# A change to a kernel

A Trainium2 kernel in raw Bass. Each change is traced through the code before it is run; then its result is given, and at the end why.

## The inputs

From the reference program:

~~~python
kernel_name = 'mk_gnn_resnorm_d4_gnn_r16_982e66'
~~~

The reference program's inputs, by name, type and shape:

~~~text
x: float32 [3125, 128]
src: int32 [103125]
dst: int32 [103125]
edge_type_3: int32 [103125]
L0_gnn_W: float32 [3, 128, 128]
L0_gnn_a_src: float32 [3, 128]
L0_gnn_a_dst: float32 [3, 128]
L0_gnn_b: float32 [3, 128]
L1_gnn_g_in: float32 [128]
L1_gnn_be_in: float32 [128]
L1_gnn_w1: float32 [128, 256]
L1_gnn_b1: float32 [256]
L1_gnn_g1: float32 [256]
L1_gnn_be1: float32 [256]
L1_gnn_w2: float32 [256, 128]
L1_gnn_b2: float32 [128]
L1_gnn_g2: float32 [128]
L1_gnn_be2: float32 [128]
L2_gnn_W: float32 [3, 128, 128]
L2_gnn_att_src: float32 [3, 4, 32]
L2_gnn_att_dst: float32 [3, 4, 32]
L2_gnn_bias: float32 [3, 128]
L2_gnn_rel_w: float32 [3]
L3_gnn_wq: float32 [128, 128]
L3_gnn_bq: float32 [128]
L3_gnn_wk: float32 [128, 128]
L3_gnn_bk: float32 [128]
L3_gnn_wv: float32 [128, 128]
L3_gnn_bv: float32 [128]
L3_gnn_wo: float32 [128, 128]
L3_gnn_bo: float32 [128]
L3_gnn_w1: float32 [128, 512]
L3_gnn_b1: float32 [512]
L3_gnn_w2: float32 [512, 128]
L3_gnn_b2: float32 [128]
L3_gnn_g1: float32 [128]
L3_gnn_be1: float32 [128]
L3_gnn_g2: float32 [128]
L3_gnn_be2: float32 [128]
~~~

## The kernel

This version passes the check below. Parts that the changes do not touch are left out, as marked.

~~~python
from contextlib import ExitStack
import concourse.bass as bass
from concourse import mybir
F32 = mybir.dt.float32
F16 = mybir.dt.float16
BF16 = mybir.dt.bfloat16
I32 = mybir.dt.int32
U32 = mybir.dt.uint32
ALU = mybir.AluOpType
ACT = mybir.ActivationFunctionType
AX = mybir.AxisListType
N = 3125
P = 125
NB = N // P
D = 128
PAD = 128
ROWS = 128
# ... lines 18 to 21 left out
DG = 5
# ... lines 23 to 28 left out
WIN = 2
STAGES = 3
EPS = 1e-5
ROUND = 12582912.0
class Chain:
    def __init__(self, eng, sem, base=0):
        self.eng, self.sem, self.n, self.base = eng, sem, 0, base
    def __call__(self, ins):
        self.n += 1
        ins.then_inc(self.sem, 1)
        self.eng.wait_ge(self.sem, self.base + self.n)
# ... lines 40 to 47 left out
def prepare(nc, K, S):
# ... lines 49 to 51 left out
    with ExitStack() as ctx:
        sb = lambda name, shape, dt: ctx.enter_context(nc.sbuf_tensor(name, shape, dt))
# ... lines 54 to 67 left out
        rows = sb("rows_of", [P, DG], U32)
# ... lines 69 to 76 left out
        wt = sb("wt", [D, 6, D], F32)
# ... lines 78 to 85 left out
        with nc.Block() as block:
# ... lines 87 to 134 left out
            def _(v):
# ... lines 136 to 208 left out
                for j in range(DG):
                    v.wait_ge(turned, 2 * WIN * (j + 1))
                    got = K.ps[0:P, j, 0:2 * WIN * P].rearrange("p (w k g) -> p w k g", w=WIN, k=2)
# ... lines 212 to 216 left out
            def _(act):
                act.wait_ge(made, 1)
                for tile in (K.stage[:].rearrange("p a r h d -> p (a r h d)"), K.total[:].rearrange("p a h d -> p (a h d)")):
                    tile = tile.rearrange("p (n w) -> p n w", w=320)
                    act.activation(tile, K.zeros[:, 0:320].unsqueeze(1).to_broadcast([ROWS, tile.shape[1], 320]), ACT.Copy)
                act.wait_ge(relw_ready, 1)
                act.activation(K.relw[:, 3:6], K.relw[:, 0:3], ACT.Exp).then_inc(relw_exp, 1)
# ... lines 224 to 250 left out
def count_edges(nc, K, S):
# ... lines 252 to 256 left out
    with ExitStack() as ctx:
        sb = lambda name, shape, dt: ctx.enter_context(nc.sbuf_tensor(name, shape, dt))
# ... lines 259 to 262 left out
        (hot, counted, taken, summed, stored, diag, wide_hot, wide_used, moved) = (
            S("count_" + n) for n in ("hot", "counted", "taken", "summed", "stored", "diag",
                                      "wide_hot", "wide_used", "moved"))
        with nc.Block() as block:
            @block.gpsimd
            def _(pool):
                with pool.Fori(0, NB) as i:
                    pool.wait_ge(moved, 5 * i + 7)
                    for own in [stage[0:P, bass.ds(i % STAGES, 1), r, bass.ds(i, 1), 0:P] for r in range(R)] + \
                            [total[0:P, bass.ds(i % 2, 1), bass.ds(i, 1), 0:P]]:
                        own = own.rearrange("p a h d -> p (a h) d")
                        pool.tensor_tensor(own, own, K.ident16[0:P, 0:P].unsqueeze(1), ALU.add).then_inc(diag, 1)
            @block.vector
            def _(v):
                wide = v.value_load(K.wide[0:1, 0:1], min_val=0, max_val=1)
# ... lines 278 to 305 left out
            def _(pe):
# ... lines 307 to 318 left out
                wide = pe.value_load(K.wide[0:1, 0:1], min_val=0, max_val=1)
# ... lines 320 to 331 left out
                with pe.Else():
                    pe.sem_inc(wide_used, 1)
                    def five_groups(i):
                        for s in range(OHS):
                            pe.wait_ge(taken, i * OHS + s + 1)
# ... lines 337 to 353 left out
            def _(act):
                act.sem_inc(taken, OHS)
# ... lines 356 to 366 left out
                with act.Fori(0, NB) as i:
                    act.wait_ge(stored, 64 * i + 64)
                    for b in range(P // DG):
                        act.wait_ge(counted, i * (P // DG) + b + 1 + OHS)
                        dst = stage[0:P, bass.ds(i % STAGES, 1), :, :, DG * b:DG * (b + 1)]
                        act.activation(dst.rearrange("p a r h d -> p (a r h) d"),
                                       K.ps[0:P, b % OHS, 0:GW].rearrange("p (x d) -> p x d", d=DG),
                                       ACT.Copy).then_inc(taken, 1)
# ... lines 375 to 378 left out
            def _(sp):
                sp.sem_inc(stored, 64 * STAGES)
                with sp.Fori(0, NB) as i:
                    sp.wait_ge(diag, 4 * i + 4)
                    sp.wait_ge(stored, 64 * i + 64 * STAGES)
                    for r in range(R):
                        sp.dma_start(K.counts[r, :, bass.ds(i, 1)].rearrange("p a h d -> p (a h d)"),
                                     stage[:, bass.ds(i % STAGES, 1), r].rearrange("p a h d -> p (a h d)")).then_inc(stored, 16)
                    sp.dma_start(K.counts_all[:, bass.ds(i, 1)].rearrange("p a h d -> p (a h d)"),
                                 total[:, bass.ds(i % 2, 1)].rearrange("p a h d -> p (a h d)")).then_inc(stored, 16)
                sp.wait_ge(stored, 64 * NB + 64 * STAGES)
@phase
def turn_to_columns(nc, K, S, tag, src, dst):
    turned = S(tag + "_turned")
    with nc.Block() as block:
        @block.tensor
        def _(pe):
            for k in range(NB):
                pe.transpose(K.ps[:, k // 4, (k % 4) * P:(k % 4 + 1) * P], src[0:P, k, 0:D],
                             K.ident[0:P, 0:P]).then_inc(turned, 1)
        def move(eng, bank):
            eng.wait_ge(turned, min(4 * bank + 4, NB))
            w = min(4 * P, N - 4 * P * bank)
            out, got = dst[:, 4 * P * bank:4 * P * bank + w], K.ps[:, bank, 0:w]
            return out, got
        @block.vector
        def _(v):
            for bank in range(0, 7, 2):
                out, got = move(v, bank)
                v.tensor_copy(out, got)
        @block.scalar
        def _(act):
# ... lines 411 to 436 stand in the diff
        sb = lambda name, shape, dt: ctx.enter_context(nc.sbuf_tensor(tag + name, shape, dt))
        st = sb("st", [D, 7, 6], F32)
        mv = sb("mv", [D, 2], F32)
        sc = sb("sc", [D, 2], F32)
        own, rstd, turned, filled_v, filled_a = (S(tag + "_" + n) for n in
                                                 ("own", "rstd", "turned", "filledv", "filleda"))
        with nc.Block() as block:
            def bank(eng, m):
                eng.wait_ge(turned, min(4 * m + 4, NB))
                w = min(500, N - 500 * m)
                return z[:, 500 * m:500 * m + w], K.ps[:, m, 0:w]
            if rows is not None:
                @block.tensor
                def _(pe):
                    for k in range(NB):
                        pe.transpose(K.ps[:, k // 4, (k % 4) * P:(k % 4 + 1) * P], rows[0:P, k, 0:D],
                                     K.ident[0:P, 0:P]).then_inc(turned, 1)
            @block.vector
            def _(v):
                link = Chain(v, own)
                for m in range(7):
                    if rows is not None and m % 2 == 0:
                        dst, got = bank(v, m)
                        v.tensor_scalar(dst, got, 1.0 if bias is None else bias, None,
                                        ALU.mult if bias is None else ALU.add).then_inc(filled_v, 1)
# ... lines 462 to 480 left out
            def _(act):
                if rows is not None:
                    for m in range(1, 7, 2):
                        dst, got = bank(act, m)
                        act.activation(dst, got, ACT.Identity, bias=0.0 if bias is None else bias).then_inc(filled_a, 1)
                act.wait_ge(own, 3)
                act.activation(mv[:, 1:2], mv[:, 1:2], ACT.Sqrt).then_inc(rstd, 1)
                act.wait_ge(own, 5 + (g is not None) + (b is not None))
                act.activation(out[:, 1700:N], z[:, 1700:N], ACT.Relu if relu else ACT.Identity,
                               bias=sc[:, 1:2], scale=sc[:, 0:1])
@phase
def rows_norm(nc, K, S, tag, x, cols=None, dst=None, store=None):
    PIECES = ((0, 12), (12, 20), (20, NB))
    by_act = lambda k: k < 16 or k == 24
    with ExitStack() as ctx:
        sb = lambda name, shape, dt: ctx.enter_context(nc.sbuf_tensor(tag + name, shape, dt))
# ... lines 497 to 499 left out
        summed, own, known, rstd, scaled, by_a, by_v, turned, stored = (S(tag + "_" + n) for n in (
# ... lines 501 to 504 left out
        with nc.Block() as block:
# ... lines 506 to 523 left out
            def _(v):
# ... lines 525 to 536 left out
                def scale(p):
# ... lines 538 to 557 left out
            def _(act):
                for p, (k0, k1) in enumerate(PIECES):
# ... lines 560 to 562 left out
                    for k in range(k0, k1):
                        if by_act(k):
                            act.activation(x[:, k], read(k), ACT.Identity, bias=shift[:, k:k + 1],
                                           scale=mv[:, k, 1:2]).then_inc(by_a, 1)
# ... lines 567 to 571 left out
            if store is not None:
                @block.sync
                def _(sp):
                    rows = store.rearrange("(b p) f -> p b f", p=P)
                    for k0, k1 in PIECES:
                        sp.wait_ge(by_a, done_a(k1))
                        sp.wait_ge(by_v, k1 - done_a(k1))
                        for h in (slice(0, 112), slice(112, P)):
                            sp.dma_start(rows[h, k0:k1], x[h, k0:k1]).then_inc(stored, 16)
                    sp.wait_ge(stored, 32 * len(PIECES))
class Scores:
    def __init__(self, sb, S, H, F, hx, rooms):
        self.H, self.F, self.W, self.sign, self.hx = H, F, D + 2 * H, 1.0 if H == 1 else -1.0, hx
        self.rooms = rooms
        self.val = sb("val", [P, rooms, 5, H, 2, F], F32)
        self.gmax = sb("gmax", [P, 2, H + 1], F32)
        self.piece = sb("piece", [P, 5], F32)
# ... lines 589 to 597 left out
        self.parts = self.mv[:, :, 0:4 * H * F].rearrange("p b (h c f) -> p b h c f", h=H, c=2)
# ... lines 599 to 628 left out
    def high(self, act, q):
        s = slice(5 * q, 5 * q + 5)
        act.wait_ge(self.vals_ready, 4 * q + 4)
        act.activation(self.parts[:, s, :, 0], self.val[:, q % self.rooms].rearrange("p b h a f -> p b h (a f)"),
                       ACT.Copy).then_inc(self.part, 1)
    def factors(self, v, link):
        H, F, FH, hx, u, val, thr, gmax = self.H, self.F, D // self.H, self.hx, self.u, self.val, self.thr, self.gmax
        for q in range(5):
            v.wait_ge(self.projv, 5 * q + 5)
            ins = v.tensor_reduce(self.piece[:, q:q + 1], hx[:, 5 * q:5 * q + 5, 0:D], AX.XY, ALU.max,
                                  apply_absolute_value=True)
# ... lines 640 to 663 left out
        val = self.val[:, q % self.rooms]
# ... lines 665 to 671 left out
    def low(self, v, q):
        s = slice(5 * q, 5 * q + 5)
        v.wait_ge(self.part, q + 1)
        v.tensor_tensor(self.parts[:, s, :, 1], self.val[:, q % self.rooms].rearrange("p b h a f -> p b h (a f)"),
                        self.parts[:, s, :, 0], ALU.subtract).then_inc(self.ready, 1)
@phase
def layer_one(nc, K, S, tag, k, counts, z, degree=False):
    F, AHEAD = D + 2, 3
    VALUES_AFTER, LOW_AFTER = {1: 2, 6: 3, 11: 4}, {3: 1, 8: 2, 13: 3, 18: 4}
    HIGH_AFTER = {1: 1, 3: 2, 7: 3, 12: 4}
    with ExitStack() as ctx:
        sb = lambda name, shape, dt: ctx.enter_context(nc.sbuf_tensor(tag + name, shape, dt))
        hx = sb("hx", [P, NB, D + 8], F32)
        Q = Scores(sb, lambda n: S(tag + "_" + n), 1, F, hx, 5)
        ad = sb("ad", [P, NB, PAD], F32)
        ct = sb("ct", [ROWS, 5, 5, 5, PAD], F16)
# ... lines 688 to 692 left out
        landed = [S(f"{tag}_landed{c}") for c in range(5)]
        (padded, mready, turns, below, masked, used, full, half, drained, root) = (S(tag + "_" + n) for n in (
            "padded", "mready", "turns", "below", "masked", "used", "full", "half", "drained", "root"))
# ... lines 696 to 700 left out
        with nc.Block() as block:
            @block.gpsimd
            def _(pool):
                pool.memset(ad[:, :, P:PAD], 0.0).then_inc(padded, 1)
                pool.wait_ge(Q.mx, 2)
                pool.partition_all_reduce(Q.gmax[:, 1], Q.gmax[:, 0], P, bass.bass_isa.ReduceOp.max).then_inc(Q.mxr, 1)
            @block.sync
            def _(sp):
                for c in range(5):
                    sp.dma_start(ct[:, c], counts[:, 0:5, 5 * c:5 * c + 5]).then_inc(landed[c], 16)
                with sp.Fori(1, 5) as g:
                    first = sp.snap(5 * g)
                    ready_first(sp, first)
                    for c in range(5):
                        sp.wait_ge(used, 25 * g + 5 * c + 5)
                        sp.dma_start(ct[:, c], counts[:, bass.ds(first, 5), 5 * c:5 * c + 5]).then_inc(landed[c], 16)
# ... lines 717 to 822 left out
            def _(pe):
                Q.project(pe, K, k, P, K.wext[:, k, D + 1:D + 2].to_broadcast([D, P]))
                pe.sem_inc(used, 25)
                def turn(g, first):
# ... lines 827 to 851 left out
def layer_heads(nc, K, S, tag, k, counts, r):
    H, F, AHEAD = 4, 33, 3
# ... lines 854 to 856 left out
    with ExitStack() as ctx:
        sb = lambda name, shape, dt: ctx.enter_context(nc.sbuf_tensor(tag + name, shape, dt))
        hx = sb("hx", [P, NB, D + 8], F32)
        num = hx[:].rearrange("p b f -> p (b f)")[:, 0:NB * HF].rearrange("p (b h f) -> p b h f", b=NB, h=H)
        Q = Scores(sb, lambda n: S(tag + "_" + n), H, F, hx, 2)
        ct = sb("ct", [ROWS, 5, 5, 5, PAD], F16)
# ... lines 863 to 868 left out
        landed = [S(f"{tag}_landed{c}") for c in range(5)]
        (padded, adst, ad_landed, masked, used, full, scaled, drained, mready, turns) = (
            S(tag + "_" + n) for n in ("padded", "adst", "ad_landed", "masked", "used", "full", "scaled", "drained",
                                       "mready", "turns"))
        with nc.Block() as block:
            @block.gpsimd
            def _(pool):
                pool.memset(adr[:, :, P:PAD], 0.0).then_inc(padded, 1)
                pool.wait_ge(Q.mx, 2)
                pool.partition_all_reduce(Q.gmax[:, 1], Q.gmax[:, 0], P, bass.bass_isa.ReduceOp.max).then_inc(Q.mxr, 1)
            @block.sync
            def _(sp):
# ... lines 881 to 890 left out
                with sp.Fori(1, 5) as g:
                    slot, first = sp.snap(g % 2), sp.snap(5 * g)
                    made, had = sp.snap(25 * g + 1), sp.snap(16 * g + 16)
# ... lines 894 to 903 left out
            def _(act):
                def turn(g, first=False):
                    act.wait_ge(ad_landed, 16 * g + 32)
                    for s in range(NB):
                        act.wait_ge(masked, 25 * g + s + 1)
                        act.sem_inc(turns, 1)
                        for n, h in enumerate(by_act(s)):
                            act.activation(msk[:, s % 5, n], ad[:, bass.ds(g % 2, 1), h]
                                           .rearrange("p a (b d) -> p (a b) d", d=PAD),
                                           ACT.Sigmoid, bias=Q.thr[:, 1, s, h:h + 1],
                                           scale=-STEEP).then_inc(mready, 1)
                        if first and s < 2:
                            Q.high(act, s + 3)
                Q.move_and_exp(act, K, adr)
                for q in range(3):
                    Q.high(act, q)
                turn(0, True)
                with act.Fori(1, 5) as g:
                    turn(g)
            @block.vector
            def _(v):
# ... lines 925 to 940 left out
                def low(q):
                    s = slice(5 * q, 5 * q + 5)
                    Q.low(v, q)
                    for p in range(2):
                        if p == 1:
                            v.wait_ge(Q.ready, 3 * q + 1)
                        v.tensor_scalar(Q.mv[:, s, (4 + p) * HF:(5 + p) * HF].rearrange("p b (h f) -> p b h f", h=H),
                                        Q.parts[:, s, :, p].rearrange("p b h (a f) -> p b h a f", a=2)[:, :, :, 1],
                                        -1.0, None, ALU.mult).then_inc(Q.ready, 1)
# ... lines 950 to 966 left out
                if r == 0:
                    bias = K.rows[0:P, 0:D]
# ... lines 969 to 1006 left out
            def _(pe):
                Q.project(pe, K, k, H, K.wext[:, k, D + H:D + 2 * H])
                pe.sem_inc(used, 25)
                def turn(g, first):
                    for s in range(NB):
                        if s % 5 == 0:
                            pe.wait_ge(landed[s // 5], 16 * g + 16)
                            if first:
                                pe.wait_ge(Q.ready, 3 * (s // 5) + 3)
                        pe.wait_ge(masked, 25 * g + s + 6)
                        vs = Q.mv[:, s]
                        for b in range(5):
                            if s == 0:
                                if first:
                                    pe.wait_ge(Q.adt, b + 1)
                                pe.wait_ge(drained, 5 * g + b + 1)
# ... lines 1023 to 1029 left out
                            for p in range(2):
                                ins = pe.matmul(K.ps[:, b, 0:2 * HF].rearrange("p (h a f) -> p h a f", h=H, a=2)[:, :, 1],
                                                ct[0:P, s // 5, b, s % 5],
                                                vs[:, (4 + p) * HF:(5 + p) * HF].rearrange("p (h f) -> p h f", h=H),
                                                start=False, stop=False, skip_group_check=True)
                            if s == NB - 1 and b < 4:
                                ins.then_inc(full, 1)
                        ins.then_inc(used, 1)
# ... lines 1038 to 1126 stand in the diff
    EXP_AT = 18
    LINKS = 6
    with ExitStack() as ctx:
        sb = lambda name, shape, dt: ctx.enter_context(nc.sbuf_tensor(tag + name, shape, dt))
        cT = sb("cT", [128, 5, 5, PAD], F16)
        cnt = sb("cnt", [P, 5], F32)
        kl = sb("kl", [P, 5, D], F32)
        pr = sb("pr", [P, 2, H * H * DH], F32)
        s = sb("s", [P, 5, H, H], F32)
# ... lines 1136 to 1155 stand in the diff
                            if j == 0:
                                pe.wait_ge(landed[g], 16 * c + 16)
                            pe.wait_ge(moved, 25 * c + (n - 3 if n >= 3 else -1) + 26)
                            for b in range(5):
                                ins = pe.transpose(T16[:, 5 + n % 3, b * PAD:b * PAD + P], ct[0:P, g, b, j],
                                                   K.ident16[0:P, 0:P])
                            ins.then_inc(turned, 1)
                        if n >= LAG:
# ... lines 1164 to 1169 stand in the diff
                                for p in range(2):
                                    ins = pe.matmul(K.ps[:, j, 0:W], cT[0:P, t % 5, b], parts[:, 5 * g + b, p],
# ... lines 1172 to 1177 stand in the diff
                    act.wait_ge(turned, 25 * c + n + 26)
                    act.wait_ge(used, 25 * c + n + 1)
                    act.activation(cT[:, n % 5, :, 0:P], T16[:, 5 + n % 3, 0:5 * PAD]
                                   .rearrange("p (b s) -> p b s", s=PAD)[:, :, 0:P], ACT.Copy).then_inc(moved, 1)
                def exponentials(c):
                    act.wait_ge(centred, c + 1)
                    act.activation(s[:], s[:], ACT.Exp).then_inc(exped, 1)
# ... lines 1185 to 1190 stand in the diff
                        move(c + 1, n)
                    exponentials(c)
                    for n in range(EXP_AT, 25):
                        move(c + 1, n)
                exponentials(4)
# ... lines 1196 to 1201 stand in the diff
                    link = Chain(v, own, LINKS * c)
                    heads = lambda first, b: qkv[:, bass.ds(5 * c + b, 1), first:first + D] \
                        .rearrange("p a (h d) -> p (a h) d", h=H)
                    v.wait_ge(used, 25 * c + 30)
                    for b in range(5):
                        v.tensor_scalar(cnt[:, b:b + 1], K.ps[0:P, b, D:W], -1.0, 1.0, ALU.add, ALU.max)
                        v.scalar_tensor_tensor(kl[:, b], K.ps[0:P, b, 0:D], span,
                                               qkv[:, bass.ds(5 * c + b, 1), D:2 * D].rearrange("p a f -> p (a f)"),
                                               ALU.mult, ALU.subtract).then_inc(drained, 1)
                    v.wait_ge(drained, 5 * c + 10)
                    link(v.reciprocal(cnt[:], cnt[:]))
                    link(v.tensor_tensor(kl[:], kl[:], cnt[:].unsqueeze(2).to_broadcast([P, 5, D]), ALU.mult))
                    for b in range(6):
                        if b < 5:
                            v.wait_ge(red, 10 * c + b + 1)
                            v.tensor_tensor(pr[:, b % 2].rearrange("p (h g d) -> p h g d", h=H, g=H),
                                            heads(0, b).unsqueeze(2).to_broadcast([P, H, H, DH]),
                                            kl[:, b].rearrange("p (g d) -> p g d", g=H).unsqueeze(1)
                                            .to_broadcast([P, H, H, DH]), ALU.mult).then_inc(mult, 1)
                        if b > 0:
                            v.wait_ge(mult, 10 * c + b)
                            v.tensor_reduce(s[:, b - 1], pr[:, (b - 1) % 2].rearrange("p (h g d) -> p h g d", h=H, g=H),
                                            AX.X, ALU.add).then_inc(red, 1)
                    v.wait_ge(red, 10 * c + 5 + 2)
                    link(v.tensor_reduce(m[:], s[:], AX.X, ALU.max))
                    v.tensor_tensor(s[:], s[:], m[:].unsqueeze(3).to_broadcast([P, 5, H, H]),
                                    ALU.subtract).then_inc(centred, 1)
# ... lines 1229 to 1232 left out
                    for b in range(6):
                        if b < 5:
                            v.wait_ge(red, 10 * c + b + 6)
                            v.tensor_tensor(pr[:, b % 2].rearrange("p (h d g) -> p h d g", h=H, d=DH),
# ... lines 1237 to 1239 left out
                                            .to_broadcast([P, H, DH, H]), ALU.mult).then_inc(mult, 1)
                        if b > 0:
                            v.wait_ge(mult, 10 * c + 5 + b)
                            v.tensor_reduce(att[:, bass.ds(5 * c + b - 1, 1)].rearrange("p a (h d) -> p (a h) d", h=H),
                                            pr[:, (b - 1) % 2].rearrange("p (h d g) -> p h d g", h=H, d=DH),
                                            AX.X, ALU.add).then_inc(red, 1)
                    assert link.n == LINKS
@phase
def linear_columns(nc, K, S, tag, outs):
    done, taken_a, taken_v = S(tag + "_done"), S(tag + "_takena"), S(tag + "_takenv")
    steps = [(o, m) for o in outs for m in range(7)]
    on_act = [o[3] is not None or (o[4] is None and m % 2 == 1) for o, m in steps]
    with nc.Block() as block:
        @block.tensor
        def _(pe):
            for n, ((dst, terms, bias, func, add), m) in enumerate(steps):
                if n >= 8:
                    a = on_act[n - 8]
                    pe.wait_ge(taken_a if a else taken_v, sum(x == a for x in on_act[:n - 7]))
                w = min(500, N - 500 * m)
                for i, (wt, src) in enumerate(terms):
                    ins = pe.matmul(K.ps[:, n % 8, 0:w], wt, src[:, 500 * m:500 * m + w], start=(i == 0),
                                    stop=(i == len(terms) - 1))
                ins.then_inc(done, 1)
        @block.scalar
        def _(act):
            for n, ((dst, terms, bias, func, add), m) in enumerate(steps):
                if on_act[n]:
                    w = min(500, N - 500 * m)
                    act.wait_ge(done, n + 1)
                    act.activation(dst[:, 500 * m:500 * m + w], K.ps[:, n % 8, 0:w], func or ACT.Identity,
                                   bias=bias).then_inc(taken_a, 1)
        @block.vector
        def _(v):
            for n, ((dst, terms, bias, func, add), m) in enumerate(steps):
                if not on_act[n]:
                    w = min(500, N - 500 * m)
                    s = slice(500 * m, 500 * m + w)
                    v.wait_ge(done, n + 1)
                    if add is None:
                        v.tensor_scalar(dst[:, s], K.ps[:, n % 8, 0:w], bias, None, ALU.add).then_inc(taken_v, 1)
# ... lines 1281 to 1307 stand in the diff
COLS = [("a", 6), ("att", 6), ("b0", 3), ("g_in", 1), ("be_in", 1), ("b1", 2), ("g1", 2), ("be1", 2), ("b2", 1),
        ("g2", 1), ("be2", 1), ("bo", 1), ("fb1", 4), ("fb2", 1), ("fg1", 1), ("fbe1", 1), ("fg2", 1), ("fbe2", 1)]
COL, NCOL = {}, 0
for _name, _n in COLS:
    COL[_name] = NCOL
    NCOL += _n
ROW_RELW = 3 * D
ROW_QKV = 3 * D + 3
NROW = ROW_QKV + 3 * D
class Names:
    pass
def build(nc, args, out):
    K = Names()
    K.src_in, K.dst_in, K.typ_in = (args[n] for n in ("src", "dst", "typ"))
    K.x_in, K.w_in, K.cols_in, K.rows_in = (args[n] for n in ("x_in", "w_in", "cols_in", "rows_in"))
    K.w1_in, K.w2_in, K.wq_in, K.wk_in = (args[n] for n in ("w1_in", "w2_in", "wq_in", "wk_in"))
    K.wv_in, K.wo_in, K.fw1_in, K.fw2_in = (args[n] for n in ("wv_in", "wo_in", "fw1_in", "fw2_in"))
    with ExitStack() as ctx:
        sb = lambda name, shape, dt: ctx.enter_context(nc.sbuf_tensor(name, shape, dt))
        S = lambda name: ctx.enter_context(nc.semaphore(name))
        col = lambda name, i=0: K.cols[:, COL[name] + i:COL[name] + i + 1]
        K.ps = ctx.enter_context(nc.psum_tensor("ps", [128, 8, 512], F32))
        K.counts = nc.dram_tensor("counts", [R, ROWS, NB, NB, PAD], F16)
        K.counts_all = nc.dram_tensor("counts_all", [ROWS, NB, NB, PAD], F16)
        K.edge_keys = nc.dram_tensor("edge_keys", [2 * E], F32)
        K.ad_rows = nc.dram_tensor("ad_rows", [4, NB, PAD], F32)
        K.x = sb("x", [P, NB, D], F32)
        K.zT = sb("zT", [D, N], F32)
        K.wext = sb("wext", [D, 6, D + 8], F32)
        K.cols = sb("cols", [D, NCOL], F32)
        K.rows = sb("rows", [128, NROW], F32)
        K.relw = sb("relw", [128, 6], F32)
        K.w1 = sb("w1", [D, 2, D], F32)
        K.w2 = sb("w2", [D, 2, D], F32)
        K.wqkv = sb("wqkv", [D, 3 * D], F32)
        K.wo = sb("wo", [D, D], F32)
        K.fw1 = sb("fw1", [D, 4, D], F32)
        K.fw2 = sb("fw2", [D, 4, D], F32)
        K.ident = sb("ident", [128, 128], F32)
        K.ident16 = sb("ident16", [128, 128], F16)
        K.zeros = sb("zeros", [ROWS, 512], BF16)
        K.dinv = sb("dinv", [P, NB], F32)
        K.dinv2 = sb("dinv2", [P, NB], F32)
        with nc.cleanup_on_exit():
            with ExitStack() as c2:
                sb2 = lambda name, shape, dt: c2.enter_context(nc.sbuf_tensor(name, shape, dt))
                K.keys = sb2("keys", [P, NCH, 2], F32)
                K.group_base = sb2("group_base", [P, NG], F32)
                K.iota_col = sb2("iota_col", [P, GE], F16)
                K.iota_pair = sb2("iota_pair", [P, PAD, WIN], F16)
                K.window_lo = sb2("window_lo", [P, NG, WIN], F16)
                K.window_col = sb2("window_col", [P, NG, WIN], F32)
                K.wide = sb2("wide", [1, 1], I32)
                K.stage = sb2("stage", [ROWS, STAGES, R, NB, PAD], F16)
                K.total = sb2("total", [ROWS, 2, NB, PAD], F16)
                prepare(nc, K)
                count_edges(nc, K)
        turn_to_columns(nc, K, "t0", K.x, K.zT)
        for l in range(3):
            tag = f"g{l}"
            with nc.cleanup_on_exit(), nc.sbuf_tensor(tag + "z", [P, NB, D], F32) as z:
                layer_one(nc, K, tag, l, K.counts_all, z, degree=(l == 0))
# ... lines 1370 to 1378 stand in the diff
            parts = sb2("parts1", [P, NB, 2, D], F16)
            span = sb2("span1", [P, 1], F32)
            ct = sb2("ct1", [ROWS, 5, 5, 5, PAD], F16)
# ... lines 1382 to 1399 stand in the diff
            tag = f"r{r}"
            with nc.cleanup_on_exit():
                layer_heads(nc, K, tag, 3 + r, K.counts[r], r)
        rows_norm(nc, K, "ln2", K.x, dst=K.zT)
        with ExitStack() as c2:
            sb2 = lambda name, shape, dt: c2.enter_context(nc.sbuf_tensor(name, shape, dt))
            att = sb2("att3", [P, NB, D], F32)
# ... lines 1407 to 1422 stand in the diff
                aT = sb3("aT", [D, N], F32)
                hid = sb3("hid", [D, 4, N], F32)
                turn_to_columns(nc, K, "t6", att, aT)
                linear_columns(nc, K, "l4", [(K.zT, [(wo[:], aT)], col("bo"), None, K.zT)])
                batch_norm(nc, K, "b4", K.zT, K.zT, col("fg1"), col("fbe1"))
                linear_columns(nc, K, "l5", [(hid[:, j], [(fw1[:, j], K.zT)], col("fb1", j), ACT.Gelu, None)
                                                for j in range(4)])
# ... lines 1430 to 1445 stand in the diff
    from concourse import mybir as _mybir
    from concourse.bass_utils import run_bass_kernel_spmd as _run
    nc = _bacc.Bacc("TRN2", target_bir_lowering=False, num_devices=1)
    arrays, args = {}, {}
    def give(name, a):
        a = _np.ascontiguousarray(a)
        arrays["in_" + name] = a
        args[name] = nc.dram_tensor("in_" + name, a.shape, _mybir.dt.from_np(a.dtype), kind="ExternalInput").ap()
    i = {k: _np.asarray(v) for k, v in inputs.items()}
    for name, key in (("src", "src"), ("dst", "dst"), ("typ", "edge_type_3")):
# ... lines 1456 to 1474 left out
~~~

## The check

Each version is built for the chip and then run in the instruction-level simulator with its race detector on. The run must end, and the outputs must be finite and agree with the reference within bounds. A version can fail by a data race, a semaphore race, a deadlock, NaN or inf, wrong values, a read of memory that it has not written, or a refusal by the build. The simulator fills memory that was never written with NaN and refuses most reads of bytes that still belong to an earlier tile.

## Change 1, to the kernel above

~~~diff
--- before.py
+++ after.py
@@ -411,26 +411,6 @@
             for bank in range(1, 7, 2):
                 out, got = move(act, bank)
                 act.activation(out, got, ACT.Copy)
-@phase
-def turn_to_rows(nc, K, S, tag, src, dst, residual=None):
-    turned = S(tag + "_turned")
-    with nc.Block() as block:
-        @block.tensor
-        def _(pe):
-            for k in range(NB):
-                pe.transpose(K.ps[0:P, k // 4, (k % 4) * D:(k % 4 + 1) * D], src[:, k * P:(k + 1) * P],
-                             K.ident[:]).then_inc(turned, 1)
-        @block.vector
-        def _(v):
-            for bank in range(7):
-                v.wait_ge(turned, min(4 * bank + 4, NB))
-                n = min(4, NB - 4 * bank)
-                out = dst[0:P, 4 * bank:4 * bank + n, 0:D]
-                got = K.ps[0:P, bank, 0:n * D].rearrange("p (b f) -> p b f", f=D)
-                if residual is None:
-                    v.tensor_copy(out, got)
-                else:
-                    v.tensor_tensor(out, got, residual[0:P, 4 * bank:4 * bank + n, 0:D], ALU.add)
 @phase
 def batch_norm(nc, K, S, tag, z, out, g=None, b=None, relu=False, rows=None, bias=None):
     with ExitStack() as ctx:
@@ -1038,89 +1018,132 @@
                 turn(0, True)
                 with pe.Fori(1, 5) as g:
                     turn(g, False)
+class Split:
+    def __init__(self, sb, S, tag, val, parts, span):
+        self.val, self.parts, self.span = val, parts, span
+        self.piece = sb(tag + "piece", [P, 5], F32)
+        self.m = sb(tag + "m", [P, 2], F32)
+        self.factor = sb(tag + "factor", [P, 1], F32)
+        self.own, self.greatest, self.known, self.scaling, self.part, self.ready = (S(tag + "_" + n) for n in (
+            "own", "greatest", "known", "scaling", "part", "ready"))
+    def greatest_of(self, v, q):
+        return v.tensor_reduce(self.piece[:, q:q + 1], self.val[:, 5 * q:5 * q + 5], AX.XY, ALU.max,
+                               apply_absolute_value=True)
+    def factors(self, v, link):
+        m, factor = self.m, self.factor
+        v.tensor_reduce(m[:, 0:1], self.piece[:], AX.X, ALU.max).then_inc(self.greatest, 1)
+        v.wait_ge(self.known, 1)
+        link(v.tensor_scalar(m[:, 1:2], m[:, 1:2], TINY, None, ALU.max))
+        link(v.reciprocal(factor[:], m[:, 1:2]))
+        v.tensor_scalar(factor[:], factor[:], TOP, None, ALU.mult).then_inc(self.scaling, 1)
+        v.tensor_scalar(self.span, m[:, 1:2], 1.0 / TOP, None, ALU.mult).then_inc(self.scaling, 1)
+    def over_partitions(self, pool):
+        pool.wait_ge(self.greatest, 1)
+        pool.partition_all_reduce(self.m[:, 1:2], self.m[:, 0:1], P, bass.bass_isa.ReduceOp.max).then_inc(self.known, 1)
+    def high(self, act, q):
+        s = slice(5 * q, 5 * q + 5)
+        act.wait_ge(self.scaling, 1)
+        act.activation(self.parts[:, s, 0, 0:D], self.val[:, s], ACT.Copy, scale=self.factor[:]).then_inc(self.part, 1)
+    def low(self, v, q):
+        s = slice(5 * q, 5 * q + 5)
+        v.wait_ge(self.scaling, 2)
+        v.wait_ge(self.part, q + 1)
+        v.scalar_tensor_tensor(self.parts[:, s, 1, 0:D], self.val[:, s], self.factor[:], self.parts[:, s, 0, 0:D],
+                               ALU.mult, ALU.subtract).then_inc(self.ready, 1)
 @phase
-def split_parts(nc, K, S, tag, val, parts, span, first, scale=None):
-    ready, part, rest, own, greatest, known, scaling = (S(tag + "_" + n) for n in (
-        "ready", "part", "rest", "own", "greatest", "known", "scaling"))
+def gather_rows(nc, K, S, tag, ct, parts, span, rows, terms=None):
+    made, taken, used, full, drained = (S(tag + "_" + n) for n in ("made", "taken", "used", "full", "drained"))
+    landed = [S(f"{tag}_landed{c}") for c in range(5)]
     with ExitStack() as ctx:
-        m = ctx.enter_context(nc.sbuf_tensor(tag + "m", [P, 2], F32))
-        factor = ctx.enter_context(nc.sbuf_tensor(tag + "factor", [P, 1], F32))
+        sb = lambda name, shape, dt: ctx.enter_context(nc.sbuf_tensor(name, shape, dt))
+        Q = Split(sb, S, tag, rows, parts, span)
         with nc.Block() as block:
             @block.sync
             def _(sp):
-                for dst, src, landed in first:
-                    sp.dma_start(dst, src).then_inc(landed, 16)
+                for c in range(5):
+                    sp.dma_start(ct[:, c], K.counts_all[:, 0:5, 5 * c:5 * c + 5]).then_inc(landed[c], 16)
+                with sp.Fori(1, 5) as g:
+                    for c in range(5):
+                        sp.wait_ge(used, 5 * g + c + 1)
+                        sp.dma_start(ct[:, c], K.counts_all[:, bass.ds(5 * g, 5), 5 * c:5 * c + 5]).then_inc(landed[c], 16)
+            @block.gpsimd
+            def _(pool):
+                Q.over_partitions(pool)
+            @block.scalar
+            def _(act):
+                for q in range(5):
+                    Q.high(act, q)
+            @block.tensor
+            def _(pe):
+                if terms is None:
+                    for k in range(NB):
+                        pe.transpose(K.ps[0:P, k // 4, (k % 4) * D:(k % 4 + 1) * D], K.zT[:, k * P:(k + 1) * P],
+                                     K.ident[:]).then_inc(made, 1)
+                else:
+                    for b in range(NB):
+                        if b >= 8:
+                            pe.wait_ge(taken, b - 7)
+                        for i, (src, wt) in enumerate(terms):
+                            ins = pe.matmul(K.ps[0:P, b % 8, 0:D], src[:, P * b:P * b + P], wt, start=(i == 0),
+                                            stop=(i == len(terms) - 1))
+                        ins.then_inc(made, 1)
+                pe.sem_inc(used, 5)
+                def turn(g, first):
+                    for s in range(NB):
+                        if s % 5 == 0:
+                            pe.wait_ge(landed[s // 5], 16 * g + 16)
+                            if first:
+                                pe.wait_ge(Q.ready, s // 5 + 1)
+                        for b in range(5):
+                            if s == 0:
+                                pe.wait_ge(drained, 5 * g + b + 1)
+                            for p in range(2):
+                                ins = pe.matmul(K.ps[:, b, 0:D], ct[0:P, s // 5, b, s % 5], parts[:, s, p],
+                                                start=(s == 0 and p == 0), stop=(s == NB - 1 and p == 1))
+                            if s == NB - 1 and b < 4:
+                                ins.then_inc(full, 1)
+                        if s % 5 == 4:
+                            ins.then_inc(used, 1)
+                turn(0, True)
+                with pe.Fori(1, 5) as g:
+                    turn(g, False)
             @block.vector
             def _(v):
-                link = Chain(v, own)
-                if scale is not None:
-                    link(v.tensor_tensor(val, val, scale[:].unsqueeze(2).to_broadcast([P, NB, D]), ALU.mult))
-                v.tensor_reduce(m[:, 0:1], val, AX.XY, ALU.max, apply_absolute_value=True).then_inc(greatest, 1)
-                v.wait_ge(known, 1)
-                link(v.tensor_scalar(m[:, 1:2], m[:, 1:2], TINY, None, ALU.max))
-                link(v.reciprocal(factor[:], m[:, 1:2]))
-                v.tensor_scalar(factor[:], factor[:], TOP, None, ALU.mult).then_inc(scaling, 1)
-                v.tensor_scalar(span, m[:, 1:2], 1.0 / TOP, None, ALU.mult)
+                link = Chain(v, Q.own)
+                v.sem_inc(drained, 5)
+                if terms is None:
+                    for bank in range(7):
+                        b0, b1 = 4 * bank, min(4 * bank + 4, NB)
+                        v.wait_ge(made, b1)
+                        v.tensor_tensor(rows[:, b0:b1], K.ps[0:P, bank, 0:(b1 - b0) * D].rearrange("p (b f) -> p b f", f=D),
+                                        K.dinv[:, b0:b1].unsqueeze(2).to_broadcast([P, b1 - b0, D]), ALU.mult
+                                        ).then_inc(taken, b1 - b0)
+                        if bank in (2, 3, 4, 5):
+                            v.wait_ge(taken, 5 * (bank - 1))
+                            Q.greatest_of(v, bank - 2)
+                else:
+                    for b in range(NB):
+                        v.wait_ge(made, b + 1)
+                        v.tensor_scalar(rows[:, b], K.ps[0:P, b % 8, 0:D], K.dinv[:, b:b + 1], None, ALU.mult
+                                        ).then_inc(taken, 1)
+                        if b % 5 == 1 and b > 5:
+                            v.wait_ge(taken, b // 5 * 5)
+                            Q.greatest_of(v, b // 5 - 1)
+                v.wait_ge(taken, NB)
+                link(Q.greatest_of(v, 4))
+                Q.factors(v, link)
                 for q in range(5):
-                    s = slice(5 * q, 5 * q + 5)
-                    v.wait_ge(scaling, 1)
-                    v.wait_ge(part, q + 1)
-                    v.scalar_tensor_tensor(val[:, s], val[:, s], factor[:], parts[:, s, 0, 0:D], ALU.mult,
-                                           ALU.subtract).then_inc(rest, 1)
-            @block.gpsimd
-            def _(pool):
-                pool.wait_ge(greatest, 1)
-                pool.partition_all_reduce(m[:, 1:2], m[:, 0:1], P, bass.bass_isa.ReduceOp.max).then_inc(known, 1)
-            @block.scalar
-            def _(act):
-                act.wait_ge(scaling, 1)
-                for q in range(5):
-                    s = slice(5 * q, 5 * q + 5)
-                    act.activation(parts[:, s, 0, 0:D], val[:, s], ACT.Copy, scale=factor[:]).then_inc(part, 1)
-                for q in range(5):
-                    s = slice(5 * q, 5 * q + 5)
-                    act.wait_ge(rest, q + 1)
-                    act.activation(parts[:, s, 1, 0:D], val[:, s], ACT.Copy)
+                    Q.low(v, q)
+                with v.Fori(0, 5) as g:
+                    for b in range(5):
+                        if b < 4:
+                            v.wait_ge(full, 4 * g + b + 1)
+                        else:
+                            v.wait_ge(used, 5 * g + 10)
+                        v.tensor_scalar(rows[:, bass.ds(5 * g + b, 1)].rearrange("p a f -> p (a f)"), K.ps[0:P, b, 0:D],
+                                        K.dinv[:, bass.ds(5 * g + b, 1)], span, ALU.mult, ALU.mult).then_inc(drained, 1)
 @phase
-def gather_in(nc, K, S, tag, ct, landed, parts, span, dst):
-    used, full, drained = S(tag + "_used"), S(tag + "_full"), S(tag + "_drained")
-    with nc.Block() as block:
-        @block.sync
-        def _(sp):
-            with sp.Fori(1, 5) as g:
-                for c in range(5):
-                    sp.wait_ge(used, 5 * g + c + 1)
-                    sp.dma_start(ct[:, c], K.counts_all[:, bass.ds(5 * g, 5), 5 * c:5 * c + 5]).then_inc(landed[c], 16)
-        @block.tensor
-        def _(pe):
-            pe.sem_inc(used, 5)
-            with pe.Fori(0, 5) as g:
-                for s in range(NB):
-                    if s % 5 == 0:
-                        pe.wait_ge(landed[s // 5], 16 * g + 16)
-                    for b in range(5):
-                        if s == 0:
-                            pe.wait_ge(drained, 5 * g + b + 1)
-                        for p in range(2):
-                            ins = pe.matmul(K.ps[:, b, 0:D], ct[0:P, s // 5, b, s % 5], parts[:, s, p],
-                                            start=(s == 0 and p == 0), stop=(s == NB - 1 and p == 1))
-                        if s == NB - 1 and b < 4:
-                            ins.then_inc(full, 1)
-                    if s % 5 == 4:
-                        ins.then_inc(used, 1)
-        @block.vector
-        def _(v):
-            v.sem_inc(drained, 5)
-            with v.Fori(0, 5) as g:
-                for b in range(5):
-                    if b < 4:
-                        v.wait_ge(full, 4 * g + b + 1)
-                    else:
-                        v.wait_ge(used, 5 * g + 10)
-                    v.tensor_scalar(dst[:, bass.ds(5 * g + b, 1)].rearrange("p a f -> p (a f)"), K.ps[0:P, b, 0:D],
-                                    K.dinv[:, bass.ds(5 * g + b, 1)], span, ALU.mult, ALU.mult).then_inc(drained, 1)
-@phase
-def attend_to_keys(nc, K, S, tag, ct, landed, parts, span, qkv, att):
+def attend_to_keys(nc, K, S, tag, ct, parts, span, qkv, att):
     W = D + 1
     H, DH = 8, 16
     LAG = 2
@@ -1136,20 +1159,37 @@
         m = sb("m", [P, 5, H], F32)
         (turned, moved, used, drained, cleared, own, mult, red, centred, exped, turns) = (S(tag + "_" + n) for n in (
             "turned", "moved", "used", "drained", "cleared", "own", "mult", "red", "centred", "exped", "turns"))
+        made, taken, unit = (S(tag + "_" + n) for n in ("made", "taken", "unit"))
+        landed = [S(f"{tag}_landed{g}") for g in range(5)]
+        Q = Split(sb, S, tag + "q", qkv[:, :, D:2 * D], parts, span)
         T16 = K.ps[:].bitcast(F16)
         with nc.Block() as block:
             @block.sync
             def _(sp):
+                for g in range(5):
+                    sp.dma_start(ct[:, g], K.counts_all[:, 5 * g:5 * g + 5, 0:5]).then_inc(landed[g], 16)
                 with sp.Fori(1, 5) as c:
                     for g in range(5):
                         sp.wait_ge(turned, 25 * c + 5 * g + 5)
                         sp.dma_start(ct[:, g], K.counts_all[:, 5 * g:5 * g + 5, bass.ds(5 * c, 5)]).then_inc(landed[g], 16)
+            @block.gpsimd
+            def _(pool):
+                pool.memset(parts[:, :, 0, D:D + 1], 1.0).then_inc(unit, 1)
+                pool.memset(parts[:, :, 1, D:D + 1], 0.0).then_inc(unit, 1)
+                Q.over_partitions(pool)
             @block.tensor
             def _(pe):
+                for b in range(NB):
+                    if b >= 8:
+                        pe.wait_ge(taken, b - 7)
+                    pe.matmul(K.ps[0:P, b % 8, 0:3 * D], K.zT[:, P * b:P * b + P], K.wqkv[:], start=True, stop=True
+                              ).then_inc(made, 1)
                 pe.wait_ge(cleared, 1)
+                pe.wait_ge(unit, 2)
+                pe.wait_ge(taken, NB)
                 pe.sem_inc(used, 5)
                 pe.sem_inc(turned, 25)
-                with pe.Fori(0, 5) as c:
+                def turn(c, first):
                     for n in range(25 + LAG):
                         if n < 25:
                             g, j = n // 5, n % 5
@@ -1164,6 +1204,8 @@
                             t = n - LAG
                             g, j = t // 5, t % 5
                             pe.wait_ge(moved, 25 * c + t + 26)
+                            if first and j == 0:
+                                pe.wait_ge(Q.ready, g + 1)
                             if t < 5:
                                 pe.wait_ge(drained, 5 * c + t + 1)
                             for b in range(5):
@@ -1172,6 +1214,9 @@
                                                     start=(g == 0 and b == 0 and p == 0),
                                                     stop=(g == 4 and b == 4 and p == 1))
                             ins.then_inc(used, 1)
+                turn(0, True)
+                with pe.Fori(1, 5) as c:
+                    turn(c, False)
             @block.scalar
             def _(act):
                 def move(c, n):
@@ -1185,6 +1230,8 @@
                 act.wait_ge(cleared, 1)
                 act.sem_inc(moved, 25)
                 for n in range(25):
+                    if n in (1, 3, 6, 11, 16):
+                        Q.high(act, (1, 3, 6, 11, 16).index(n))
                     move(0, n)
                 with act.Fori(0, 4) as c:
                     for n in range(EXP_AT):
@@ -1196,6 +1243,19 @@
             @block.vector
             def _(v):
                 v.memset(cT[:], 0.0).then_inc(cleared, 1)
+                head = Chain(v, Q.own)
+                bias = K.rows[0:P, ROW_QKV:NROW]
+                for b in range(NB):
+                    v.wait_ge(made, b + 1)
+                    v.tensor_tensor(qkv[:, b], K.ps[0:P, b % 8, 0:3 * D], bias, ALU.add).then_inc(taken, 1)
+                    if b % 5 == 1 and b > 5:
+                        v.wait_ge(taken, b // 5 * 5)
+                        Q.greatest_of(v, b // 5 - 1)
+                v.wait_ge(taken, NB)
+                head(Q.greatest_of(v, 4))
+                Q.factors(v, head)
+                for q in range(5):
+                    Q.low(v, q)
                 v.sem_inc(drained, 5)
                 v.sem_inc(red, 2)
                 with v.Fori(0, 5) as c:
@@ -1281,27 +1341,6 @@
                     else:
                         v.scalar_tensor_tensor(dst[:, s], K.ps[:, n % 8, 0:w], bias, add[:, s], ALU.add,
                                                ALU.add).then_inc(taken_v, 1)
-@phase
-def linear_rows(nc, K, S, tag, terms, W, dst, bias=None):
-    done, taken = S(tag + "_done"), S(tag + "_taken")
-    with nc.Block() as block:
-        @block.tensor
-        def _(pe):
-            for b in range(NB):
-                if b >= 8:
-                    pe.wait_ge(taken, b - 7)
-                for i, (src, wt) in enumerate(terms):
-                    ins = pe.matmul(K.ps[0:P, b % 8, 0:W], src[:, P * b:P * b + P], wt, start=(i == 0),
-                                    stop=(i == len(terms) - 1))
-                ins.then_inc(done, 1)
-        @block.vector
-        def _(v):
-            for b in range(NB):
-                v.wait_ge(done, b + 1)
-                if bias is None:
-                    v.tensor_copy(dst[:, b, 0:W], K.ps[0:P, b % 8, 0:W]).then_inc(taken, 1)
-                else:
-                    v.tensor_tensor(dst[:, b, 0:W], K.ps[0:P, b % 8, 0:W], bias, ALU.add).then_inc(taken, 1)
 STEEP = 1.0e8
 TOP = 16384.0
 TINY = 1e-30
@@ -1370,9 +1409,6 @@
                 batch_norm(nc, K, tag + "b", K.zT, K.zT, relu=True, rows=z, bias=col("b0", l))
         with nc.cleanup_on_exit():
             rows_norm(nc, K, "ln0", K.x, cols=K.zT, dst=K.zT)
-        def counts_by_destination(tag, ct):
-            landed = [nc.alloc_semaphore(f"{tag}_landed{c}") for c in range(5)]
-            return landed, [(ct[:, c], K.counts_all[:, 0:5, 5 * c:5 * c + 5], landed[c]) for c in range(5)]
         with nc.cleanup_on_exit(), ExitStack() as c2:
             sb2 = lambda name, shape, dt: c2.enter_context(nc.sbuf_tensor(name, shape, dt))
             z = sb2("z1", [P, NB, D], F32)
@@ -1382,18 +1418,12 @@
             wide = sb2("wide1", [D, 2, N], F32)
             w1, w2 = K.w1, K.w2
             batch_norm(nc, K, "b1", K.zT, K.zT, col("g_in"), col("be_in"))
-            turn_to_rows(nc, K, "r1", K.zT, z)
-            landed, first = counts_by_destination("c1", ct)
-            split_parts(nc, K, "p1", z[:], parts, span[:], first, scale=K.dinv)
-            gather_in(nc, K, "c1", ct, landed, parts, span[:], z)
+            gather_rows(nc, K, "c1", ct, parts, span[:], z[:])
             turn_to_columns(nc, K, "t2", z, K.zT)
             linear_columns(nc, K, "l1", [(wide[:, j], [(w1[:, j], K.zT)], col("b1", j), None, None) for j in range(2)])
             for j in range(2):
                 batch_norm(nc, K, f"b2{j}", wide[:, j], wide[:, j], col("g1", j), col("be1", j), relu=True)
-            linear_rows(nc, K, "l2", [(wide[:, j], w2[:, j]) for j in range(2)], D, z)
-            landed, first = counts_by_destination("c2", ct)
-            split_parts(nc, K, "p2", z[:], parts, span[:], first, scale=K.dinv)
-            gather_in(nc, K, "c2", ct, landed, parts, span[:], z)
+            gather_rows(nc, K, "c2", ct, parts, span[:], z[:], [(wide[:, j], w2[:, j]) for j in range(2)])
             batch_norm(nc, K, "b3", K.zT, K.zT, col("g2"), col("be2"), relu=True, rows=z, bias=col("b2"))
             rows_norm(nc, K, "ln1", K.x, cols=K.zT, dst=K.zT)
         for r in range(R):
@@ -1407,16 +1437,10 @@
             with ExitStack() as c3:
                 sb3 = lambda name, shape, dt: c3.enter_context(nc.sbuf_tensor(name, shape, dt))
                 qkv = sb3("qkv", [P, NB, 3 * D], F32)
-                ks = sb3("ks", [P, NB, D], F32)
-                linear_rows(nc, K, "l3", [(K.zT, K.wqkv[:])], 3 * D, qkv, K.rows[0:P, ROW_QKV:NROW])
-                with nc.sbuf_tensor("parts3", [P, NB, 2, D + 1], F16) as parts, \
-                        nc.sbuf_tensor("span3", [P, 1], F32) as span:
-                    with nc.sbuf_tensor("ct3", [ROWS, 5, 5, 5, PAD], F16) as ct:
-                        landed = [nc.alloc_semaphore(f"c3_landed{g}") for g in range(5)]
-                        first = [(ct[:, g], K.counts_all[:, 5 * g:5 * g + 5, 0:5], landed[g]) for g in range(5)]
-                        key_values(nc, K, qkv, ks, parts)
-                        split_parts(nc, K, "p3", ks[:], parts, span[:], first)
-                        attend_to_keys(nc, K, "c3", ct, landed, parts, span[:], qkv, att)
+                parts = sb3("parts3", [P, NB, 2, D + 1], F16)
+                span = sb3("span3", [P, 1], F32)
+                ct = sb3("ct3", [ROWS, 5, 5, 5, PAD], F16)
+                attend_to_keys(nc, K, "c3", ct, parts, span[:], qkv, att)
             with ExitStack() as c3:
                 sb3 = lambda name, shape, dt: c3.enter_context(nc.sbuf_tensor(name, shape, dt))
                 wo, fw1, fw2 = K.wo, K.fw1, K.fw2
@@ -1430,16 +1454,6 @@
                 linear_columns(nc, K, "l6", [(K.zT, [(fw2[:, j], hid[:, j]) for j in range(4)], col("fb2"), None, K.zT)])
                 batch_norm(nc, K, "b5", K.zT, K.zT, col("fg2"), col("fbe2"))
                 rows_norm(nc, K, "ln3", K.x, cols=K.zT, store=out)
-@phase
-def key_values(nc, K, S, qkv, ks, parts):
-    with nc.Block() as block:
-        @block.vector
-        def _(v):
-            v.tensor_copy(ks[:, :, 0:D], qkv[:, :, D:2 * D])
-        @block.gpsimd
-        def _(pool):
-            pool.memset(parts[:, :, 0, D:D + 1], 1.0)
-            pool.memset(parts[:, :, 1, D:D + 1], 0.0)
 def kernel(**inputs):
     import numpy as _np
     import concourse.bacc as _bacc
~~~

### Trace

1. The diff, in order.
 - `turn_to_rows` is removed. It filled z from PSUM banks 0-6.
 - `Split` is added, with piece, m, factor and the semaphores own, greatest, known, scaling, part, ready.
 - `split_parts` and `gather_in` become `gather_rows` (banks 0-7, then 0-4; ct, parts, rows).
 - `attend_to_keys` gains its own `landed`, the memsets of parts' last column, the qkv projection (banks b % 8), a peeled `turn(0, True)` with `Q.ready` waits, `Q.high` calls among the moves, and `Q.low` calls before `v.sem_inc(drained, 5)`.
 - `linear_rows`, `counts_by_destination` and `key_values` are removed, as is ks. The call sites follow.

2. Does `gather_rows` with `terms is None` read rows before they are written? `taken` rises 4, 8, 12, 16, 20, 24, 25.
 - At bank 2 the wait is 5, first met by 8, and piece 0 reads rows 0-4 from banks 0 and 1.
 - At bank 3 the wait is 10, met by 12, for rows 5-9.
 - At bank 4 the wait is 15, met by 16. At bank 5 the wait is 20, met by 20.
 - The last piece waits for 25.
 Each wait covers its rows, and one engine makes all the increments.

3. With `terms` given, `b % 5 == 1 and b > 5` selects b = 6, 11, 16, 21. At b = 6 the wait is 5 and piece 0 is reduced. At b = 21 the wait is 20 and piece 3 is reduced. Piece 4 follows `taken` = 25. PE at b = 8 waits for `taken` 1 before it rewrites bank 0, and at b = 24 it waits for 17, which frees bank 0 again. No PSUM overlap remains.

4. Are factor and span complete when they are used? `link(Q.greatest_of(v, 4))` stands before the reduction of piece. The Pool all-reduce waits for `greatest` 1, and Vector waits for `known` 1. Clamp and reciprocal are chained. The scaling of factor gives `scaling` 1 and span gives 2. `high` needs 1 and `low` needs 2. `low` also waits for `part` q + 1, so the upper half exists before it is subtracted. The operands are SBUF on all three engines; Pool touches no PSUM.

5. Can the gather's PE turn collide or stall? In `turn(0, True)`, `pe.wait_ge(Q.ready, 1)` comes after every Vector read of the projection banks, because the lows follow them. `v.sem_inc(drained, 5)` stands first in Vector's stream there, so `drained` >= 1 holds at once. Scalar runs its five highs with nothing between them, so `part` reaches 5 and `ready` reaches 5 without help from PE's turns. The last block waits for `used` 10 at g = 0: 5 initial plus 5 from s = 4, 9, 14, 19, 24. SP at g = 1, c = 0 waits for 6, the first increment past the initial 5. This phase completes, and the drain writes rows only after all lows and highs have read them.

6. In `attend_to_keys`, who writes parts? Pool writes column D of both halves and gives `unit` 2, and PE waits for 2. `high` and `low` write 0:D, disjoint from that column. The projection uses 384 fp32 of a bank, within the 512 fp32 that the Trainium skill's PSUM page gives. PE waits for `taken` 25 before transposing into banks 5-7. The memory is written and the banks are free.

7. Space: ks (25 * 128 * 4 = 12800 bytes a partition) is gone. piece, m and factor add 32 bytes. parts, ct and qkv were already live together. Use falls.

8. Does the peeled turn progress? PE after the projection: `cleared` 1, `unit` 2, `taken` 25, then `used` = 5 and `turned` = 25.
 - n = 0, 1, 2: the transposes wait for `moved` >= 25, which `act.sem_inc(moved, 25)` supplies. `turned` becomes 26, 27, 28.
 - Still at n = 2, `n >= LAG` gives t = 0. PE waits for `moved` 26, then `Q.ready` 1, then, as t < 5, `pe.wait_ge(drained, 5 * c + t + 1)`, that is `drained` >= 1.

9. Who raises `drained` to 1? The increments are `v.sem_inc(drained, 5)` and those of the drain loop. The first now stands after `for q in range(5): Q.low(v, q)`, and the drain loop stands after that. Vector must therefore pass `v.wait_ge(self.part, 5)` first.

10. Can `part` reach 5 by then? Scalar's stream, by hand:
 - n = 0: `move(0, 0)` needs `turned` 26 and `used` 1. Met; `moved` becomes 26.
 - n = 1: `high(0)` needs `scaling` 1. Vector gets there without PE's turn. `part` = 1. `move(0, 1)` needs `turned` 27. Met.
 - n = 2: `move(0, 2)` needs `turned` 28. Met.
 - n = 3: `high(1)` runs and `part` = 2. `move(0, 3)` needs `turned` 25 + 3 + 1 = 29.
 `turned` 29 comes from PE's transposes at n = 3, which follow the matmuls of t = 0 in PE's program.
 Vector runs low(0) and low(1), `ready` = 2, then stops at `part` >= 3. `high(2)` sits at n = 6, behind `move(0, 3)`.

11. Is there another way out? The cycle: PE waits for `drained` 1; Vector for `part` 3 before it raises `drained`; Scalar for `turned` 29 before it issues `high(2)`; PE's fourth transpose group comes after its wait. A slower or faster schedule changes nothing, since each wait stands earlier in its own engine's stream than the action that the next one needs. `move(0, 5)` would also need `used` 6, a t = 0 matmul. Pool and SP increment none of these three semaphores. Before the change the lows belonged to an earlier phase, and `drained` got its 5 straight after the memset.

12. The remaining edits are removals and renamed call sites. `landed` is now created in the phase that uses it, and each first load targets the same slices. Nothing there fails earlier.

13. Forecast: the two gathers should run clean. The attention phase must stop in its first turn on every schedule, with PE on `drained`, Vector on `part` and Scalar on `turned`. No race or wrong value was found ahead of it.

Verdict before the run: it deadlocks (chance of passing: 3 in 100).

### Result

The version deadlocked.

~~~text
DeadlockException: Deadlock detected!
simulate(): machine quiescent with 36 timeline(s) still parked — deadlock:
  core 0 I-28048: parked on SemWait { wait: SyncWait { sync_type: semaphore, id: 113, ant_name: Some("c3_drained"), wait_mode: sem_ge_imm, wait_value: Some(1), wait_reg: None }, receive_overhead_ns: 29 }
  core 0 I-28996: parked on SemWait { wait: SyncWait { sync_type: semaphore, id: 110, ant_name: Some("c3_turned"), wait_mode: sem_ge_imm, wait_value: Some(29), wait_reg: N
~~~

## Trying a fix

Steps 8 to 11 found this fault. `c3_drained` at 1 is PE's wait, and `c3_turned` at 29 is Scalar's in `move(0, 3)`. The message is cut before any `part` wait. `v.sem_inc(drained, 5)` must precede the lows; after `Q.factors`, every projection read has finished.

~~~diff
--- before.py
+++ after.py
@@ -1255,7 +1255,7 @@
                 head(Q.greatest_of(v, 4))
                 Q.factors(v, head)
+                v.sem_inc(drained, 5)
                 for q in range(5):
                     Q.low(v, q)
-                v.sem_inc(drained, 5)
                 v.sem_inc(red, 2)
                 with v.Fori(0, 5) as c:
~~~

PE's t = 0 then needs only `ready` 1, which `high(0)` and `low(0)` supply. Later, t = 5, 10, 15, 20 need `ready` 2 to 5; their highs stand at n = 3, 6, 11, 16, behind moves that PE has already served. The total of `drained` and the space are unchanged. PE still waits for `taken` 25 before reusing a bank in the turn. The remaining risk is a race in the overlapped head or a fault in left-out lines. Chance of passing: 90 in 100.

The patched version passed the check.

The run confirms that moving `v.sem_inc(drained, 5)` ahead of the lows cures the deadlock with `red` left in place; it was not run on a chip. No fused phase or overlap is given up, and `gather_rows` already credits first. "must precede the lows" is too strong: the credit has to precede the third low. "needs only `ready` 1" omits `moved` 26, which `move(0, 0)` supplies.

## Why change 1 failed

A credit for a free buffer has to be given before its giver waits on work that the credit's taker lets through only once it has the credit. The rule comes from the code and the runs. Before the change a phase boundary kept every wait on `part` ahead of the turn. A chip would be harmed too: the Trainium skill's page on debugging hangs lists an unsatisfiable set of semaphore waits as a cause of a hang.

The trace in hindsight. The forecast was right, and steps 8 to 11 decided it. Two of the three predicted waits are in the printed message with the same values; Vector's wait on `part` 3 rests on the code alone. The stop in `c3`, together with the pass of the patched version, which moves one increment only, settles the doubts of steps 2 to 7 about `taken`, `scaling`, the banks and space as far as the check reaches.

To carry over. When work that waits on another engine is fused into a phase ahead of a `sem_inc` that pre-credits a buffer, check whether that other engine can supply it before any engine, itself or one that it waits on, has to have the credit; follow each engine's stream to its first unmet wait.
